# A change to a kernel

A Trainium2 kernel in raw Bass. Each change is traced through the code before it is run; then its result is given, and at the end why.

## The inputs

From the reference program:

~~~python
kernel_name = 'mk_flamingo_gated_d2_seqx_r4_3807a4'
~~~

The reference program's inputs, by name, type and shape:

~~~text
x: float32 [16, 256, 256]
ctx_1024: float32 [16, 256, 256]
g_xattn: float32 [2]
g_ffn: float32 [2]
L0_xattn_Wq: float32 [256, 256]
L0_xattn_bq: float32 [256]
L0_xattn_Wk: float32 [256, 256]
L0_xattn_bk: float32 [256]
L0_xattn_Wv: float32 [256, 256]
L0_xattn_bv: float32 [256]
L0_xattn_Wo: float32 [256, 256]
L0_xattn_bo: float32 [256]
L0_ffn_gate_w: float32 [8, 256]
L0_ffn_w1: float32 [8, 256, 896]
L0_ffn_w2: float32 [8, 896, 256]
L0_ffn_w3: float32 [8, 256, 896]
L1_xattn_Wq: float32 [256, 256]
L1_xattn_bq: float32 [256]
L1_xattn_Wk: float32 [256, 256]
L1_xattn_bk: float32 [256]
L1_xattn_Wv: float32 [256, 256]
L1_xattn_bv: float32 [256]
L1_xattn_Wo: float32 [256, 256]
L1_xattn_bo: float32 [256]
L1_ffn_router_weight: float32 [16, 256]
L1_ffn_e_bias: float32 [16]
L1_ffn_gate_w: float32 [16, 128, 256]
L1_ffn_up_w: float32 [16, 128, 256]
L1_ffn_down_w: float32 [16, 256, 128]
L1_ffn_sh_gate_w: float32 [256, 256]
L1_ffn_sh_up_w: float32 [256, 256]
L1_ffn_sh_down_w: float32 [256, 256]
~~~

## The kernel

This version passes the check below. Parts that the changes do not touch are left out, as marked.

~~~python
import math
from contextlib import ExitStack
import numpy as np
import concourse.bass as bass
from concourse import mybir
F32 = mybir.dt.float32
F16 = mybir.dt.float16
U32 = mybir.dt.uint32
ACT = mybir.ActivationFunctionType
ALU = mybir.AluOpType
AX = mybir.AxisListType
P = 128
D = 256
KT = D // P
B, S = 16, 256
TT = S // P
NT = B * TT
# ... lines 18 to 20 left out
H, DH = 16, 16
SLOT = 32
GH = P // SLOT
G = H // GH
EPS = 1e-5
def flamingo_kernel(nc, a, out):
# ... lines 27 to 30 left out
    def hold(eng, counter, value):
        eng.wait_ge(counter, value)
# ... lines 33 to 44 left out
    psum = nc.alloc_psum_tensor("ps", [P, 8, 512], F32)
# ... lines 46 to 78 left out
    def layernorm_scale(tag):
        ve = sem(f"{tag}_var_eps")
        sq = sem(f"{tag}_sqrt")
        ch = sem(f"{tag}_rstd_chain")
        with nc.Block() as block:
            @block.vector
            def _(dve):
# ... lines 86 to 95 left out
                ):
                    step().then_inc(ch, 1)
                    n += 1
                    dve.wait_ge(ch, n)
# ... lines 100 to 103 left out
    PER = dict(xn=1, tx=1, tc=1, kp=1, qp=1, vp=1, k1t=1, q1t=1, k2t=1, q2t=2, sc=8, mx=8, av=4, ot=2, ont=1, y=1,
               xh=1, ch=1, kh=1, qh=1, vv=1, k1=1, q1=1, k2=1, ex=8, take=2, oh=1,
               xl=1, cl=1, kl=1, ql=1, q2=2, max=8, rd=2, on=2, ol=1, xnew=1, st=2, agg=2,
               krot=1, qrot=1, kf=1, qf=1, kdup=1, qdup=1, mask=8)
    rope_only = ("krot", "qrot", "kf", "qf")
    asem = {k: sem("a_" + k) for k in PER}
    ctx_in = [sem("a_ctx_in0"), sem("a_ctx_in1")]
    def attention(L):
# ... lines 112 to 114 left out
        causal_band = L == 1
        SPAN = 3 * P if causal_band else 2 * S
        xin = sb("ctx_in", [P, 2, TT, D], F32)
        xn = sb("xn", [P, 2, TT, D], F32)
        xT = sb("xT", [P, 2, KT, S], F16)
        cT = sb("cT", [P, 2, KT, S], F16)
        wk = sb("wk", [P, 2, KT, D], F16)
        wq = sb("wq", [P, 2, KT, D], F16)
        wv = sb("wv", [P, 2, KT, D], F16)
        wo = sb("wo", [P, 2, KT, D], F16)
        bk = sb("bk", [P, D], F16)
        bq = sb("bq", [P, D], F16)
        bo = sb("bo", [P, D], F16)
        ones = sb("ones", [P, P], F16)
        kT1 = sb("kT1", [P, TT, H, SLOT], F16)
        kT2 = sb("kT2", [P, TT, H, SLOT], F16)
        qT1 = sb("qT1", [P, TT, H, SLOT], F16)
        qT2 = sb("qT2", [P, 2, TT, H, SLOT], F16)
# ... lines 133 to 141 left out
        oT = sb("oT", [P, 2, KT, S], F16)
        stt = sb("row_stats", [P, TT, 6], F32)
        if causal_band:
            kf = sb("k_rotated", [P, TT, D], F32)
            kr = sb("k_swapped", [P, TT, D], F32)
            qf = sb("q_rotated", [P, TT, D], F32)
# ... lines 148 to 186 left out
        with nc.Block() as block:
            @block.sync
            def _(sp):
                for i, k in enumerate(("wk", "wq", "wv", "wo")):
                    width = 2 * D if i < 2 else D
                    sp.dma_start(wld[:, i, :, 0:width], a[f"L{L}_{k}"].rearrange("p k n -> p k n")).then_inc(wl[i], 16)
                for i, k in enumerate(("bk", "bq")):
                    sp.dma_start(bcol[:, i, :], a[f"L{L}_{k}"]).then_inc(bl, 16)
                for p0 in (0, SLOT):
                    sp.dma_start(brow[p0:p0 + 1, :], a[f"L{L}_bo"]).then_inc(bl, 16)
                sp.dma_start(bvc[:, :], a[f"L{L}_bv"]).then_inc(bl, 16)
# ... lines 198 to 204 left out
            def _(pool):
# ... lines 206 to 208 left out
                pool.memset(ones[:, :], 1.0).then_inc(b_set, 1)
# ... lines 210 to 252 left out
            def _(act):
                A = nc.scalar.activation
                act.wait_ge(bl, 16 * 5)
                A(brep[:, :, :, :], bcol[:, :, :].unsqueeze(3).broadcast_to([P, 2, G, P]), ACT.Copy).then_inc(b_rep, 1)
                for i in range(4):
# ... lines 258 to 261 left out
                    src = heads16[i] if i < 2 else plain[i - 2]
# ... lines 263 to 267 left out
                    else:
                        A(dst, src, ACT.Copy).then_inc(w_hi, 1)
                act.wait_ge(b_set, 1)
                act.wait_ge(b_T, 1)
                for i, t in enumerate((bk, bq)):
                    A(by_head(bhi[:, i, :]), bias_rows[i], ACT.Copy)
                    A(by_head(t[0:1, :]), bias_rows[i][0:1], ACT.Copy)
                act.wait_ge(bo_sum, 1)
                A(bo[0:1, :], brow[0:1, :], ACT.Copy)
                A(bhi[SLOT:SLOT + 1, 2, :], brow[SLOT:SLOT + 1, :], ACT.Copy).then_inc(b_hi, 1)
                if causal_band:
                    act.wait_ge(r_T, 1)
                    for i, t in enumerate((cos, sin)):
                        A(t[:, :, :], psum[:, 1, i * 2 * P:(i + 1) * 2 * P].rearrange("p (t n) -> p t n", t=TT)[:, :, 0:DH],
                          ACT.Copy)
            @block.vector
            def _(dve):
                V = nc.vector
                dve.wait_ge(wl[3], 16)
                V.tensor_scalar(wld[:, 3, :, 0:D], wld[:, 3, :, 0:D], gate[:, 2 * L:2 * L + 1], None, ALU.mult)\
                 .then_inc(w_sc, 1)
                for i in range(4):
                    dve.wait_ge(w_hi, i + 1)
                    src = heads16[i] if i < 2 else plain[i - 2]
                    if i < 2:
                        for c in range(KT):
                            V.tensor_tensor(split[i][:, 1, c], src[:, c], split[i][:, 0, c], ALU.subtract)
                    else:
                        V.tensor_tensor(split[i][:, 1], src, split[i][:, 0], ALU.subtract)
                dve.wait_ge(bl, 16 * 5)
                dve.wait_ge(bo_mm, 1)
                for p0 in (0, SLOT):
                    row = brow[p0:p0 + 1, :]
                    last = V.scalar_tensor_tensor(row, row, gate[p0:p0 + 1, 2 * L:2 * L + 1],
# ... lines 302 to 304 left out
                for i, t in enumerate((bk, bq)):
                    V.tensor_tensor(by_head(t[SLOT:SLOT + 1, :]), bias_rows[i][SLOT:SLOT + 1],
                                    by_head(bhi[SLOT:SLOT + 1, i, :]), ALU.subtract)
                V.tensor_tensor(bo[SLOT:SLOT + 1, :], brow[SLOT:SLOT + 1, :], bhi[SLOT:SLOT + 1, 2, :], ALU.subtract)
        pro.close()
        waited_for = {}
        def need(eng, name, m, k=0):
            if 0 <= m < B:
                value = (m if name in rope_only else B * L + m) * PER[name] + k + 1
                if waited_for.get((eng, name), 0) < value:
                    waited_for[eng, name] = value
                    eng.wait_ge(asem[name], value)
        def need_latest(eng, *events):
            for name, m, k in events:
                if 0 <= m < B:
                    need(eng, name, m, k)
                    return
# ... lines 322 to 326 left out
        with nc.Block() as block:
            @block.sync
            def _(sp):
                for m in range(B):
                    need(sp, "tc", m - 2)
                    sp.dma_start(xin[:, m % 2, :, :], ctx_dram[m, :, :, :]).then_inc(ctx_in[m % 2], 16)
            @block.tensor
            def _(pe):
                mm = nc.tensor.matmul
                def input_transposes(m, bank, src, counter):
                    for c in range(KT):
                        for t in range(TT):
# ... lines 339 to 355 stand in the diff
                            last = nc.tensor.transpose(
                                half16[bank - 4][:, i * S + t * P:i * S + (t + 1) * P],
                                src[:, t, g * GH:(g + 1) * GH, :].rearrange("p h r -> p (h r)"), ident16[:, :])
                    last.then_inc(asem[counter], 1)
                def scores_and_maxima(i, s):
                    scoring, maxing = 0 <= i < B, 0 <= i + 1 < B
                    g, jp = step(s)
                    ja = [2 * jp, 2 * jp + 1]
                    jb = [2 * (1 - jp), 2 * (1 - jp) + 1]
                    u, w_ = i % 3, (i + 1) % 3
                    if scoring:
                        need(pe, "k1", i)
                        need(pe, "q1", i)
                        need(pe, "k2", i)
                        need(pe, "q2", i, g // 2)
                        need_latest(pe, ("ex", i, s - 1) if s else ("ex", i - 1, 7))
                    if maxing:
                        need(pe, "k1", i + 1)
                        need(pe, "q1", i + 1)
                        need_latest(pe, ("max", i + 1, s - 1) if s else ("max", i, 7))
                        if causal_band:
                            for b_ in range(2):
                                mm(MX[:, b_, 0:SPAN], ident16[:, :], masks[:, :], start=True, stop=False)
                    def score(kt, second):
                        q0 = kt * P if causal_band else 0
                        c0 = kt * S
                        for b_, j in enumerate(ja):
                            r = slice(j * SLOT, (j + 1) * SLOT)
                            lhs, rhs = (K2[:, u], Q2[:, :, :]) if second else (K1[:, u], Q1[:, u])
                            last = mm(SC[:, b_, c0:c0 + S - q0], lhs[r, g, kt * P:(kt + 1) * P], rhs[r, g, q0:S],
                                      start=not second, stop=second, tile_position=(j * SLOT, 0))
                        if kt == TT - 1 and second:
                            last.then_inc(asem["sc"], 1)
                    def maximum(t):
                        k1_ = (t + 1) * P if causal_band else S
                        c0 = t * P if causal_band else t * S
                        for b_, j in enumerate(jb):
                            r = slice(j * SLOT, (j + 1) * SLOT)
                            last = mm(MX[:, b_, c0:c0 + k1_], Q1[r, w_, g, t * P:(t + 1) * P], K1[r, w_, g, 0:k1_],
                                      start=not causal_band, stop=t == TT - 1 or not causal_band, tile_position=(j * SLOT, 0))
                        if t == TT - 1:
                            last.then_inc(asem["mx"], 1)
# ... lines 398 to 404 left out
                def values(i, g):
                    need(pe, "mask", i, 2 * g + 1)
                    need(pe, "vv", i)
                    need_latest(pe, ("take", i, g // 2 - 1) if g >= 2 else ("take", i - 1, 1))
                    for kt in range(TT):
                        q0 = kt * P if causal_band else 0
                        for j in range(GH):
                            last = mm(psum[j * SLOT:(j + 1) * SLOT, 6, (g % 2) * S + q0:(g % 2 + 1) * S],
                                      v[:, i % 4, kt, g * GH + j, :], pr[:, g % 2, j, kt * S:(kt + 1) * S - q0],
                                      start=kt == 0, stop=kt == TT - 1, tile_position=(0, j * SLOT))
                    last.then_inc(asem["av"], 1)
                def tokens_of_o(m, t):
                    need(pe, "take", m, 1)
                    if t:
                        need(pe, "on", m, 0)
                    else:
                        need(pe, "xnew", m - 1)
                    for g in range(G):
                        last = nc.tensor.transpose(psum[:, 7, g * P:(g + 1) * P], o[:, g, t * P:(t + 1) * P],
                                                   ident32[:, :])
                    last.then_inc(asem["ot"], 1)
                def columns_of_o(m):
                    need(pe, "on", m, 1)
                    for c in range(KT):
                        for t in range(TT):
# ... lines 430 to 465 stand in the diff
                                need(pe, "k1", i + 2)
# ... lines 467 to 472 stand in the diff
                                need_latest(pe, ("cl", i + 3, 0), ("q2", i, 1), ("vv", i + 2, 0))
                                slot_transposes(5, kT2, range(G), "k2t")
                            if x3:
# ... lines 476 to 512 stand in the diff
                def exp(i, s):
                    g, jp = step(s)
                    need(act, "sc", i, s)
                    need_latest(act, ("av", i, g - 2) if g >= 2 else ("av", i - 1, g + 2))
                    A(pr[:, g % 2, 2 * jp:2 * jp + 2, :], SC[:, :, 0:SPAN], ACT.Exp,
                      scale=1.0 / math.sqrt(DH)).then_inc(asem["ex"], 1)
                def upper(dst, bank, counter):
                    A(dst, psum[:, bank, :].rearrange("p (c s) -> p c s", c=KT), ACT.Copy).then_inc(asem[counter], 1)
                def heads_of(t):
                    return t.rearrange("p t (h d) -> p (t h) d", d=DH)
                def slots_of(t):
                    return t.rearrange("p t h r -> p (t h) r")
                def take(m, k):
                    need(act, "av", m, 2 * k + 1)
                    need(act, "ot", m - 1, 1)
# ... lines 528 to 546 stand in the diff
                             .then_inc(asem["k1"], 1)
                        if s == 2:
                            if x3:
                                need(act, "tc", i + 3)
                                need(act, "vp", i + 2)
                                upper(cT[:, 0], 5, "ch")
                            if x2:
                                need(act, "q1t", i + 2)
                                A(Q1[:, (i + 2) % 3], half16[0].rearrange("p (g s) -> p g s", g=G), ACT.Copy)\
                                 .then_inc(asem["q1"], 1)
                        if s == 3 and x2:
                            need(act, "k2t", i + 2)
                            A(K2[:, (i + 2) % 3], half16[1].rearrange("p (g s) -> p g s", g=G), ACT.Copy)\
                             .then_inc(asem["k2"], 1)
                        if s == 4:
                            if x3 and not causal_band:
# ... lines 563 to 571 stand in the diff
                                A(slots_of(kT1)[:, :, 0:DH], heads_of(kf), ACT.Copy).then_inc(asem["kh"], 1)
                            if x3 and not causal_band:
                                need(act, "qp", i + 3)
# ... lines 575 to 594 stand in the diff
                    need(pool, "tx", m - 2)
                    for t in range(TT):
                        nt = m * TT + t
                        last = pool.tensor_scalar(xn[:, m % 2, t, :], x[:, nt, :], rstd[:, nt:nt + 1],
                                                  nmr[:, nt:nt + 1], ALU.mult, ALU.add)
                    last.then_inc(asem["xn"], 1)
                def mask(i, s):
                    g, jp = step(s)
                    need(pool, "ex", i, s)
                    blocks = pr[:, g % 2, 2 * jp:2 * jp + 2, :].rearrange("p j (b n) -> p j b n", n=P)
                    if causal_band:
# ... lines 606 to 609 left out
                        nc.gpsimd.affine_select(one, one, [[0, 2], [-1, P]], ALU.is_ge, 0.0, base=0,
                                                channel_multiplier=1).then_inc(asem["mask"], 1)
                    else:
                        two = blocks[:, :, 0:4:3, :]
                        pool.tensor_tensor(two, two, half[:, :].unsqueeze(1).unsqueeze(1).broadcast_to([P, 2, 2, P]),
                                           ALU.mult).then_inc(asem["mask"], 1)
                kslots = [t.rearrange("p t h r -> p (t h) r") for t in (kT1, kT2)]
                def copies_of_k(m):
                    need(pool, "kh", m)
                    need(pool, "k1t", m - 1)
                    pool.tensor_copy(kslots[0][:, :, DH:SLOT], kslots[0][:, :, 0:DH]).then_inc(asem["kdup"], 1)
                    if causal_band:
                        need(pool, "k2t", m - 1)
                        pool.tensor_tensor(kslots[1][:, :, 0:DH], kf[:, :, :].rearrange("p t (h d) -> p (t h) d", d=DH),
                                           kslots[0][:, :, 0:DH], ALU.subtract).then_inc(asem["kl"], 1)
                def copies_of_q(m):
                    need(pool, "qh", m)
                    need(pool, "q2t", m - 2, 1)
                    first = qT1[:, :, :, :].rearrange("p t h r -> p (t h) r")
                    second = qT2[:, m % 2].rearrange("p t h r -> p (t h) r")
                    pool.tensor_copy(second[:, :, 0:DH], first[:, :, 0:DH]).then_inc(asem["qdup"], 1)
                    if causal_band:
                        pool.tensor_tensor(first[:, :, DH:SLOT], qf[:, :, :].rearrange("p t (h d) -> p (t h) d", d=DH),
                                           first[:, :, 0:DH], ALU.subtract).then_inc(asem["ql"], 1)
# ... lines 634 to 641 stand in the diff
                        x3 = 0 <= i + 3 < B
# ... lines 643 to 655 stand in the diff
                def maximum(m, s):
                    g, jp = step(s)
                    need(dve, "mx", m, s)
                    h0 = g * GH + 2 * (1 - jp)
                    if causal_band:
                        for t in range(TT):
                            last = V.tensor_reduce(qT2[:, m % 2, t, h0:h0 + 2, DH], MX[:, :, t * P:(2 * t + 1) * P],
                                                   AX.X, ALU.max, negate=True)
                    else:
                        last = V.tensor_reduce(qT2[:, m % 2, :, h0:h0 + 2, DH].rearrange("p t h -> p h t"),
                                               MX.rearrange("p h (t k) -> p h t k", t=TT), AX.X, ALU.max, negate=True)
                    last.then_inc(asem["max"], 1)
                def lower(dst, bank, hi, counter):
                    V.tensor_tensor(dst, psum[:, bank, :].rearrange("p (c s) -> p c s", c=KT), hi, ALU.subtract)\
                     .then_inc(asem[counter], 1)
                def rotate(m, bank, f_, r_, proj, counter):
                    need(dve, proj, m)
                    by_head = psum[:, bank, :].rearrange("p (t h d) -> p t h d", t=TT, d=DH)
# ... lines 674 to 680 left out
                    V.tensor_tensor(r4[:, :, :, h8:DH], by_head[:, :, :, 0:h8], table(sin, h8, DH), ALU.mult)\
                     .then_inc(asem[counter], 1)
                def reciprocals(m, t):
                    need(dve, "ot", m, t)
                    heads = psum[:, 7, :].rearrange("p (h r) -> p h r", r=SLOT)
                    V.reciprocal(rd[:, t, :], heads[:, :, DH]).then_inc(asem["rd"], 1)
                def normalise(m, t):
                    heads = psum[:, 7, :].rearrange("p (h r) -> p h r", r=SLOT)
                    need(dve, "rd", m, t)
                    V.tensor_tensor(on[:, t, :].rearrange("p (h d) -> p h d", h=H), heads[:, :, 0:DH],
                                    rd[:, t, :].unsqueeze(2).broadcast_to([P, H, DH]), ALU.mult)\
                     .then_inc(asem["on"], 1)
                def take_q2(m, k, bank):
                    need(dve, "q2t", m, k)
                    need(dve, "sc", m - 1, 4 * k + 3)
                    V.tensor_copy(Q2[:, 2 * k:2 * k + 2, :], half16[bank - 4][:, 0:2 * S]
                                  .rearrange("p (g s) -> p g s", g=2)).then_inc(asem["q2"], 1)
# ... lines 698 to 737 stand in the diff
                                need(dve, "kh", i + 3)
                                need(dve, "k2t", i + 2)
# ... lines 740 to 756 stand in the diff
                            V.tensor_tensor(both, psum[:, 7, :].rearrange("p (t d) -> p t d", t=TT), both, ALU.add)\
                             .then_inc(asem["xnew"], 1)
        stack.close()
    def moe0():
        E0, F0 = 8, 896
        FT = F0 // P
        ROWS = B * CAP
        CH = 256
        NC = ROWS // CH
        CT = CH // P
        STEPS = E0 * NC
# ... lines 768 to 779 left out
        xn = rb("xn", [P, NT, D], F32)
        xT = rb("xT32", [P, KT, RT * P], F32)
# ... lines 782 to 792 left out
        oh = rb("one_hot", [P, 2, RT, E0], F32)
# ... lines 794 to 813 left out
        ch = sem("m0_chain")
# ... lines 815 to 825 left out
        with nc.Block() as block:
# ... lines 827 to 864 left out
            def _(act):
                def take(n):
                    act.wait_ge(xT_done, n + 1)
                    if n:
                        act.wait_ge(lg_done, n)
                    nc.scalar.activation(xT[:, :, :], psum[:, 0:4, :].rearrange("p b s -> p (b s)")
                                         .rearrange("p (c s) -> p c s", c=KT), ACT.Copy).then_inc(xT_out, 1)
# ... lines 872 to 888 left out
            def _(dve):
                V = nc.vector
                def normalise(n):
                    for t in range(RT):
                        nt = n * RT + t
                        last = V.tensor_scalar(xn[:, nt, :], x[:, nt, :], mv[:, nt, 0:1], rstd[:, nt:nt + 1],
                                               ALU.subtract, ALU.mult)
                    last.then_inc(xn_ready, 1)
                steps = 0
                def link(ins):
                    nonlocal steps
                    steps += 1
                    ins.then_inc(ch, 1)
                    dve.wait_ge(ch, steps)
                normalise(0)
                for n in range(RG):
# ... lines 905 to 928 left out
                    V.tensor_tensor(msk[:, :, :], oh[:, 0, :, :], oh[:, 1, :, :], ALU.add).then_inc(m_ready, 1)
# ... lines 930 to 961 left out
        xT = fb("xT", [P, 2, 2, KT, ROWS], F16)
# ... lines 963 to 983 left out
        with nc.Block() as block:
            @block.sync
            def _(sp):
                for counter, number in ((w_loaded, 48), (w_hi, 3), (w_lo, 3), (rows_in, 16), (rT_done, 1),
                                        (xT_hi, 1), (xT_lo, 1), (h_done, FT), (s_done, FT), (g_done, FT), (hh, FT),
                                        (hl, FT), (y_done, 1), (y_out, 1), (y_free, 1)):
                    sp.sem_inc(counter, number)
        def both_(eng, prepare, compute, e, u, c, n):
            compute(u, c, n, lambda: prepare(e + 1, 1 - u, c, n + NC))
        with nc.Block() as block:
# ... lines 994 to 1014 left out
            def _(pe):
                mm = nc.tensor.matmul
# ... lines 1017 to 1076 left out
            def _(act):
                A = nc.scalar.activation
                def prepare(e, u, c, q):
                    act.wait_ge(rT_done, q + 2)
                    A(xT[:, u, 0, :, bass.ds(c * CH, CH)], psum[:, 3, :].rearrange("p (c s) -> p c s", c=KT),
                      ACT.Copy).then_inc(xT_hi, 1)
                def weights(e, u):
                    for m in range(3):
                        act.wait_ge(w_loaded, (e + 2) * 48)
                        A(wh[:, u, 0, m, :], wl[:, m, :], ACT.Copy).then_inc(w_hi, 1)
                def compute(u, c, n, fill):
                    for f_ in range(FT):
                        act.wait_ge(h_done, (n + 1) * FT + f_ + 1)
                        act.wait_ge(g_done, (n + 1) * FT + f_ - 1)
                        A(hsb[:, f_ % 2, :], psum[:, f_ % 3, 0:CH], ACT.Silu).then_inc(s_done, 1)
                        upper(n, f_)
                    fill()
                def upper(n, f_):
                    act.wait_ge(g_done, (n + 1) * FT + f_ + 1)
                    if f_ == 0:
                        act.wait_ge(y_done, n + 1)
                    A(hT[:, 0, f_, :], hp[:, f_ % 2, :], ACT.Copy).then_inc(hh, 1)
# ... lines 1099 to 1114 left out
            def _(dve):
                V = nc.vector
                def prepare(e, u, c, q):
                    dve.wait_ge(xT_hi, q + 2)
                    V.tensor_tensor(xT[:, u, 1, :, bass.ds(c * CH, CH)],
                                    psum[:, 3, :].rearrange("p (c s) -> p c s", c=KT),
                                    xT[:, u, 0, :, bass.ds(c * CH, CH)], ALU.subtract).then_inc(xT_lo, 1)
# ... lines 1122 to 1126 left out
                def lower(n, f_):
                    dve.wait_ge(hh, (n + 1) * FT + f_ + 1)
                    V.tensor_tensor(hT[:, 1, f_, :], hp[:, f_ % 2, :], hT[:, 0, f_, :], ALU.subtract).then_inc(hl, 1)
# ... lines 1130 to 1162 left out
        with nc.Block() as block:
            @block.sync
            def _(sp):
                for counter, number in ((gi_ready, 1), (used, NB * 2 * TT), (st_chain, 5)):
                    sp.sem_inc(counter, number)
# ... lines 1168 to 1197 left out
    def moe1():
# ... lines 1199 to 1217 left out
        xn = rb("xn", [P, 2, RT, D], F32)
        xT = rb("xT32", [P, KT, RT * P], F32)
# ... lines 1220 to 1236 left out
        oh = rb("one_hot", [P, RT, K1, E1], F32)
# ... lines 1238 to 1251 left out
        ch = sem("m1_chain")
# ... lines 1253 to 1263 left out
        with nc.Block() as block:
# ... lines 1265 to 1296 left out
            def _(act):
                A = nc.scalar.activation
                n_ = NE // NL
                for c in range(NL):
                    act.wait_ge(w_loaded, 16 * (c + 1))
                    A(wh[:, 0, c * n_:(c + 1) * n_, :], wl[:, :, :], ACT.Copy).then_inc(w_hi, 1)
                for n in range(RG):
# ... lines 1304 to 1306 left out
                    A(xT[:, :, :], transposed, ACT.Copy).then_inc(xT_out, 1)
                    A(xTa[:, 0, :, n * RT * P:(n + 1) * RT * P], transposed, ACT.Copy).then_inc(xT_hi, 1)
# ... lines 1309 to 1314 left out
            def _(dve):
# ... lines 1316 to 1322 left out
                def link(ins):
                    nonlocal steps
                    steps += 1
                    ins.then_inc(ch, 1)
                    dve.wait_ge(ch, steps)
                def normalise(n):
                    if n > 1:
                        dve.wait_ge(xT_done, n - 1)
                    for t in range(RT):
                        nt = n * RT + t
                        last = V.tensor_scalar(xn[:, n % 2, t, :], x[:, nt, :], mv[:, nt, 0:1], rstd[:, nt:nt + 1],
                                               ALU.subtract, ALU.mult)
                    last.then_inc(xn_ready, 1)
# ... lines 1336 to 1402 left out
        with nc.Block() as block:
            @block.sync
            def _(sp):
                for counter, number in ((h_done, 3), (s_done, 3), (g_done, 3), (hh, 3), (hl, 3), (y_done, 3),
                                        (y_add, 3 * CT)):
                    sp.sem_inc(counter, number)
# ... lines 1409 to 1419 left out
        with nc.Block() as block:
            @block.tensor
            def _(pe):
                mm = nc.tensor.matmul
                def wt(half, e, m):
# ... lines 1425 to 1448 left out
            def _(act):
                A = nc.scalar.activation
                def head(c, e, u, n):
                    act.wait_ge(h_done, n + 4)
                    act.wait_ge(g_done, n + 1)
                    A(hsb[:, u, :], psum[:, 2 * u, :], ACT.Silu).then_inc(s_done, 1)
                    act.wait_ge(g_done, n + 4)
                    act.wait_ge(y_done, n + 1)
                    A(hT[:, u, 0, :], hp[:, u, :], ACT.Copy).then_inc(hh, 1)
# ... lines 1458 to 1499 left out
def _constants():
# ... lines 1501 to 1514 left out
    k2 = np.zeros((2, GH, SLOT, GH, G, S), np.float16)
# ... lines 1516 to 1522 left out
    for L in range(2):
# ... lines 1524 to 1542 left out
    for L in range(2):
# ... lines 1544 to 1576 left out
~~~

## The check

Each version is built for the chip and then run in the instruction-level simulator with its race detector on. The run must end, and the outputs must be finite and agree with the reference within bounds. A version can fail by a data race, a semaphore race, a deadlock, NaN or inf, wrong values, a read of memory that it has not written, or a refusal by the build. The simulator fills memory that was never written with NaN and refuses most reads of bytes that still belong to an earlier tile.

## Change 1, to the kernel above

~~~diff
--- before.py
+++ after.py
@@ -339,17 +339,17 @@
                             last = nc.tensor.transpose(psum[:, bank, c * S + t * P:c * S + (t + 1) * P],
                                                        src[:, m % 2, t, c * P:(c + 1) * P], ident32[:, :])
                     last.then_inc(asem[counter], 1)
-                def project(bank, src, wt, bias, counter):
-                    for t in range(TT):
-                        k = 0
-                        for c in range(KT):
-                            for xs_, ws_ in ((0, 0), (0, 1), (1, 0)):
-                                last = mm(psum[:, bank, t * D:(t + 1) * D], src[:, xs_, c, t * P:(t + 1) * P],
-                                          wt[:, ws_, c, :], start=k == 0, stop=bias is None and k == 5)
-                                k += 1
-                        if bias is not None:
-                            last = mm(psum[:, bank, t * D:(t + 1) * D], ones[:, :], bias[:, :], start=False, stop=True)
-                    last.then_inc(asem[counter], 1)
+                def project(t, bank, src, wt, bias, counter):
+                    k = 0
+                    for c in range(KT):
+                        for xs_, ws_ in ((0, 0), (0, 1), (1, 0)):
+                            last = mm(psum[:, bank, t * D:(t + 1) * D], src[:, xs_, c, t * P:(t + 1) * P],
+                                      wt[:, ws_, c, :], start=k == 0, stop=bias is None and k == 5)
+                            k += 1
+                    if bias is not None:
+                        last = mm(psum[:, bank, t * D:(t + 1) * D], ones[:, :], bias[:, :], start=False, stop=True)
+                    if t == TT - 1:
+                        last.then_inc(asem[counter], 1)
                 def slot_transposes(bank, src, groups, counter):
                     for i, g in enumerate(groups):
                         for t in range(TT):
@@ -430,36 +430,32 @@
                             last = nc.tensor.transpose(psum[:, 7, c * S + t * P:c * S + (t + 1) * P],
                                                        on[:, t, c * P:(c + 1) * P], ident32[:, :])
                     last.then_inc(asem["ont"], 1)
-                for i in range(-3, B + 1):
+                for i in range(-4, B + 1):
                     for s in range(8):
                         scores_and_maxima(i, s)
-                        x3, x2, x0 = 0 <= i + 3 < B, 0 <= i + 2 < B, 0 <= i < B
-                        o1 = 0 <= i - 1 < B
+                        x4, x3, x2 = 0 <= i + 4 < B, 0 <= i + 3 < B, 0 <= i + 2 < B
+                        x1, x0, o1 = 0 <= i + 1 < B, 0 <= i < B, 0 <= i - 1 < B
                         if s == 0:
-                            if x3:
-                                need(pe, "xn", i + 3)
-                                need(pe, "q2", i, 0)
-                                input_transposes(i + 3, 4, xn, "tx")
+                            if x0:
+                                need(pe, "max", i, 7)
+                                need(pe, "qdup", i)
+                                need_latest(pe, ("vv", i + 3, 0), ("k2", i + 2, 0), ("q2", i - 1, 1))
+                                slot_transposes(5, qT2[:, i % 2], (2, 3), "q2t")
                             if o1:
                                 values(i - 1, 3)
                         if s == 1:
-                            if x0:
-                                need(pe, "max", i, 7)
-                                need(pe, "qdup", i)
-                                need_latest(pe, ("vv", i + 2, 0), ("q2", i - 1, 1))
-                                slot_transposes(5, qT2[:, i % 2], (2, 3), "q2t")
+                            if o1:
+                                tokens_of_o(i - 1, 0)
+                            if x3:
+                                pe.wait_ge(ctx_in[(i + 3) % 2], 16 * (B // 2 * L + (i + 3) // 2 + 1))
+                                need_latest(pe, ("q2", i, 1), ("vv", i + 2, 0))
+                                input_transposes(i + 3, 5, xin, "tc")
                             if x2:
                                 need(pe, "kh", i + 2)
                                 need(pe, "kdup", i + 2)
                                 need_latest(pe, ("xl", i + 3, 0), ("q2", i, 0))
                                 slot_transposes(4, kT1, range(G), "k1t")
-                            if o1:
-                                tokens_of_o(i - 1, 0)
                         if s == 2:
-                            if x3:
-                                pe.wait_ge(ctx_in[(i + 3) % 2], 16 * (B // 2 * L + (i + 3) // 2 + 1))
-                                need_latest(pe, ("q2", i, 1), ("vv", i + 2, 0))
-                                input_transposes(i + 3, 5, xin, "tc")
                             if x2:
                                 need(pe, "qh", i + 2)
                                 need(pe, "ql", i + 2)
@@ -467,6 +463,8 @@
                                 slot_transposes(4, qT1, range(G), "q1t")
                             if x0:
                                 values(i, 0)
+                            if o1:
+                                tokens_of_o(i - 1, 1)
                         if s == 3:
                             if x2:
                                 need(pe, "kl", i + 2)
@@ -476,37 +474,47 @@
                                 need(pe, "ch", i + 3)
                                 need(pe, "cl", i + 3)
                                 need_latest(pe, ("q1", i + 2, 0), ("xl", i + 3, 0))
-                                project(4, cT, wk, bk, "kp")
+                                for t in range(TT):
+                                    project(t, 4, cT, wk, bk, "kp")
+                        if s == 4:
                             if o1:
-                                tokens_of_o(i - 1, 1)
-                        if s == 4:
+                                columns_of_o(i - 1)
+                            if x0:
+                                values(i, 1)
                             if x3:
                                 need(pe, "xh", i + 3)
                                 need(pe, "xl", i + 3)
                                 need_latest(pe, ("k2", i + 2, 0), ("cl", i + 3, 0))
-                                project(5, xT, wq, bq, "qp")
-                            if x0:
-                                values(i, 1)
-                            if o1:
-                                columns_of_o(i - 1)
+                                project(0, 5, xT, wq, bq, "qp")
                         if s == 5:
-                            if 0 <= i + 1 < B:
+                            if x3:
+                                project(1, 5, xT, wq, bq, "qp")
+                            if x1:
                                 need(pe, "max", i + 1, 3)
                                 need(pe, "qdup", i + 1)
-                                need(pe, "krot" if causal_band else "kl", i + 3)
-                                need(pe, "q1", i + 2)
-                                need(pe, "q2", i, 0)
+                                need_latest(pe, ("krot" if causal_band else "kl", i + 3, 0), ("q1", i + 2, 0), ("q2", i, 0))
                                 slot_transposes(4, qT2[:, (i + 1) % 2], (0, 1), "q2t")
-                        if s == 6:
-                            if x3:
-                                need(pe, "qrot" if causal_band else "ql", i + 3)
-                                project(5, cT, wv, None, "vp")
-                            if x0:
-                                values(i, 2)
                             if o1:
                                 need(pe, "oh", i - 1)
                                 need(pe, "ol", i - 1)
-                                project(7, oT, wo, bo, "y")
+                                project(0, 7, oT, wo, bo, "y")
+                        if s == 6:
+                            if x0:
+                                values(i, 2)
+                            if x3:
+                                need(pe, "qrot" if causal_band else "ql", i + 3)
+                                project(0, 5, cT, wv, None, "vp")
+                        if s == 7:
+                            if o1:
+                                project(1, 7, oT, wo, bo, "y")
+                            if x3:
+                                project(1, 5, cT, wv, None, "vp")
+                            if x4:
+                                need(pe, "xn", i + 4)
+                                need(pe, "q2", i + 1, 0)
+                                need(pe, "q1", i + 2)
+                                need(pe, "krot" if causal_band else "kl", i + 3)
+                                input_transposes(i + 4, 4, xn, "tx")
             @block.scalar
             def _(act):
                 A = nc.scalar.activation
@@ -528,19 +536,14 @@
                     A(o[:, 2 * k:2 * k + 2, :], psum[:, 6, :].rearrange("p (g s) -> p g s", g=2), ACT.Copy)\
                      .then_inc(asem["take"], 1)
                 bank_of = {b_: psum[:, b_, :].rearrange("p (a d) -> p a d", d=DH) for b_ in (4, 5)}
-                for i in range(-3, B + 1):
+                for i in range(-4, B + 1):
                     for s in range(8):
                         if 0 <= i < B:
                             exp(i, s)
-                        x3, x2, x0 = 0 <= i + 3 < B, 0 <= i + 2 < B, 0 <= i < B
-                        o1 = 0 <= i - 1 < B
-                        if s == 0:
-                            if x3:
-                                need(act, "tx", i + 3)
-                                need(act, "qp", i + 2)
-                                upper(xT[:, 0], 4, "xh")
-                            if o1:
-                                take(i - 1, 1)
+                        x4, x3, x2 = 0 <= i + 4 < B, 0 <= i + 3 < B, 0 <= i + 2 < B
+                        x0, o1 = 0 <= i < B, 0 <= i - 1 < B
+                        if s == 0 and o1:
+                            take(i - 1, 1)
                         if s == 1 and x2:
                             need(act, "k1t", i + 2)
                             A(K1[:, (i + 2) % 3], half16[0].rearrange("p (g s) -> p g s", g=G), ACT.Copy)\
@@ -563,9 +566,13 @@
                                 need(act, "kp", i + 3)
                                 need(act, "k1t", i + 2)
                                 A(slots_of(kT1)[:, :, 0:DH], bank_of[4], ACT.Copy).then_inc(asem["kh"], 1)
+                            if o1:
+                                need(act, "ont", i - 1)
+                                need(act, "y", i - 2)
+                                upper(oT[:, 0], 7, "oh")
+                        if s == 5:
                             if x0:
                                 take(i, 0)
-                        if s == 5:
                             if x3 and causal_band:
                                 need(act, "kf", i + 3)
                                 need(act, "k1t", i + 2)
@@ -575,20 +582,21 @@
                                 need(act, "q1t", i + 2)
                                 need(act, "qdup", i + 2)
                                 A(slots_of(qT1)[:, :, 0:DH], bank_of[5], ACT.Copy).then_inc(asem["qh"], 1)
-                            if o1:
-                                need(act, "ont", i - 1)
-                                need(act, "y", i - 2)
-                                upper(oT[:, 0], 7, "oh")
-                        if s == 7 and x3:
-                            if causal_band:
-                                need(act, "qf", i + 3)
-                                need(act, "q1t", i + 2)
-                                need(act, "qdup", i + 2)
-                                A(slots_of(qT1)[:, :, 0:DH], heads_of(qf), ACT.Copy).then_inc(asem["qh"], 1)
-                            need(act, "vp", i + 3)
-                            need(act, "av", i - 1, 3)
-                            A(v[:, (i + 3) % 4].rearrange("p t h r -> p (t h) r")[:, :, 0:DH], bank_of[5], ACT.Copy)\
-                             .then_inc(asem["vv"], 1)
+                        if s == 6 and x3 and causal_band:
+                            need(act, "qf", i + 3)
+                            need(act, "q1t", i + 2)
+                            need(act, "qdup", i + 2)
+                            A(slots_of(qT1)[:, :, 0:DH], heads_of(qf), ACT.Copy).then_inc(asem["qh"], 1)
+                        if s == 7:
+                            if x3:
+                                need(act, "vp", i + 3)
+                                need(act, "av", i - 1, 3)
+                                A(v[:, (i + 3) % 4].rearrange("p t h r -> p (t h) r")[:, :, 0:DH], bank_of[5],
+                                  ACT.Copy).then_inc(asem["vv"], 1)
+                            if x4:
+                                need(act, "tx", i + 4)
+                                need(act, "qp", i + 3)
+                                upper(xT[:, 0], 4, "xh")
             @block.gpsimd
             def _(pool):
                 def norm(m):
@@ -634,8 +642,7 @@
                 def sums(m, f_, r_, rot, ready):
                     need(pool, rot, m)
                     pool.tensor_tensor(f_[:, :, :], f_[:, :, :], r_[:, :, :], ALU.add).then_inc(asem[ready], 1)
-                norm(0)
-                for i in range(-3, B + 1):
+                for i in range(-4, B + 1):
                     for s in range(8):
                         if 0 <= i < B:
                             mask(i, s)
@@ -643,13 +650,14 @@
                         if s == 4 and x3 and causal_band:
                             sums(i + 3, kf, kr, "krot", "kf")
                         if s == 5 and x3:
-                            copies_of_k(i + 3)
                             if causal_band:
                                 sums(i + 3, qf, qr, "qrot", "qf")
-                        if s == 6 and 0 <= i + 4 < B:
-                            norm(i + 4)
-                        if s == 7 and x3:
-                            copies_of_q(i + 3)
+                            copies_of_k(i + 3)
+                        if s == 6:
+                            if 0 <= i + 4 < B:
+                                norm(i + 4)
+                            if x3:
+                                copies_of_q(i + 3)
             @block.vector
             def _(dve):
                 V = nc.vector
@@ -698,40 +706,39 @@
                 bank_of = {b_: psum[:, b_, :].rearrange("p (a d) -> p a d", d=DH) for b_ in (4, 5)}
                 slots = {k: t[:, :, :, :].rearrange("p t h r -> p (t h) r")
                          for k, t in (("k1", kT1), ("k2", kT2), ("q1", qT1))}
-                for i in range(-3, B + 2):
+                for i in range(-4, B + 2):
                     for s in range(8):
-                        x3, x2, x0 = 0 <= i + 3 < B, 0 <= i + 2 < B, 0 <= i < B
-                        o1 = 0 <= i - 1 < B
+                        x3, x1, x0 = 0 <= i + 3 < B, 0 <= i + 1 < B, 0 <= i < B
+                        o1, o2 = 0 <= i - 1 < B, 0 <= i - 2 < B
                         if s == 2 and o1:
-                            reciprocals(i - 1, 0)
-                        if s == 4 and o1:
+                            normalise(i - 1, 0)
+                        if s == 3 and o1:
                             reciprocals(i - 1, 1)
-                        if 0 <= i + 1 < B:
+                        if x1:
                             maximum(i + 1, s)
-                        if s == 0:
-                            if x3:
-                                need(dve, "xh", i + 3)
-                                lower(xT[:, 1], 4, xT[:, 0], "xl")
-                            if 0 <= i - 2 < B:
+                        if s == 0 and x3:
+                            need(dve, "xh", i + 3)
+                            lower(xT[:, 1], 4, xT[:, 0], "xl")
+                        if s == 1:
+                            if x0:
+                                take_q2(i, 1, 5)
+                            if o2:
                                 need(dve, "xnew", i - 2)
                                 for t in range(TT):
                                     V.bn_stats(stt[:, t, :], x[:, (i - 2) * TT + t, :]).then_inc(asem["st"], 1)
-                        if s == 1:
-                            if x0:
-                                take_q2(i, 1, 5)
-                            if 0 <= i - 2 < B:
+                            if o1:
+                                reciprocals(i - 1, 0)
+                        if s == 2 and x3:
+                            need(dve, "ch", i + 3)
+                            lower(cT[:, 1], 5, cT[:, 0], "cl")
+                        if s == 3:
+                            if o1:
+                                normalise(i - 1, 1)
+                            if o2:
                                 for t in range(TT):
                                     need(dve, "st", i - 2, t)
                                     V.bn_aggr(mv[:, (i - 2) * TT + t, :], stt[:, t, :]).then_inc(asem["agg"], 1)
-                        if s == 2:
-                            if o1:
-                                normalise(i - 1, 0)
-                            if x3:
-                                need(dve, "ch", i + 3)
-                                lower(cT[:, 1], 5, cT[:, 0], "cl")
                         if s == 4:
-                            if o1:
-                                normalise(i - 1, 1)
                             if x3 and causal_band:
                                 rotate(i + 3, 4, kf, kr, "kp", "krot")
                             if x3 and not causal_band:
@@ -740,17 +747,17 @@
                                 V.tensor_tensor(slots["k2"][:, :, 0:DH], bank_of[4], slots["k1"][:, :, 0:DH],
                                                 ALU.subtract).then_inc(asem["kl"], 1)
                         if s == 5:
+                            if o1:
+                                need(dve, "oh", i - 1)
+                                lower(oT[:, 1], 7, oT[:, 0], "ol")
                             if x3 and causal_band:
                                 rotate(i + 3, 5, qf, qr, "qp", "qrot")
                             if x3 and not causal_band:
                                 need(dve, "qh", i + 3)
                                 V.tensor_tensor(slots["q1"][:, :, DH:SLOT], bank_of[5], slots["q1"][:, :, 0:DH],
                                                 ALU.subtract).then_inc(asem["ql"], 1)
-                            if 0 <= i + 1 < B:
-                                take_q2(i + 1, 0, 4)
-                        if s == 6 and o1:
-                            need(dve, "oh", i - 1)
-                            lower(oT[:, 1], 7, oT[:, 0], "ol")
+                        if s == 6 and x1:
+                            take_q2(i + 1, 0, 4)
                         if s == 7 and o1:
                             need(dve, "y", i - 1)
                             both = x[:, (i - 1) * TT:i * TT, :]
~~~

### Trace

Step 1. The hunks, in diff order.
- `project` gains an argument `t`. It issues one 256-column half of a bank per call, and increments only at `t == TT - 1`.
- The PE loop starts at -4. Its `q2t` for groups (2,3), into bank 5, moves from s1 to s0 with a new `need_latest` list. `tc` moves from s2 to s1, ahead of `k1t`. `tokens_of_o` moves within s1 and from s3 to s2. `columns_of_o` goes first in s4. `qp`, `vp` and `y` are split over two steps. `tx` moves to s7 of the previous trip. The `q2t` for groups (0,1) gets a `need_latest` in place of three needs.
- On ACT, `xh` moves to s7 for i+4, `oh` to s4, `take(i,0)` to s5, and the causal `qh` to s6.
- On Pool, the preset `norm(0)` is replaced by trip -4. `sums` of q now precedes `copies_of_k`, and `copies_of_q` moves to s6.
- On DVE, reciprocals, normalise, bn_stats/bn_aggr, `ol` and `take_q2(i+1,0)` are reordered.

Step 2. `project`. With TT = 2, t=0 issues six or seven matmuls and no increment, and t=1 ends with one increment of 1. PER is 1 for kp, qp, vp and y, so counts are unchanged. Each half starts its own group with `start=k == 0` in columns 0..255 or 256..511. The groups are still sequential in their bank, and half 0 is complete before half 1 clears bits. Splitting across steps matters if another bank 5 or 7 write falls between the halves. For `qp`, between s4 and s5, come scores and maxima, whose banks `SC` and `MX` are defined in left-out lines. For `vp`, between s6 and s7, the only visible addition is `y` in bank 7. For `y`, between s5 and s6/s7, come `values` in bank 6 and `vp` in bank 5. Nothing intrudes.

Step 3. Start of trip -4, L=0. PE s7 has x4 (m=0): it waits xn(0), while q2(-3), q1(-2) and kl(-1) are out of range and skipped. Pool trip -4 s6 runs `norm(0)`, whose tx(-2) is skipped, so xn reaches 1. PE issues tx(0). ACT s7 waits tx(0), skips qp(-1), and produces xh(0). The removed preset `norm(0)` is therefore supplied by the trip.

Step 4. Trip -3. DVE s0 gives xl(0). PE s1 waits ctx_in[0] at 16 and gives tc(0). ACT s2 gives ch(0) and DVE s2 gives cl(0). PE s3 waits ch, cl and xl, then gives kp(0). ACT s4 gives kh(0) and DVE s4 gives kl(0). PE s4/s5 gives qp(0), then ACT qh(0) and DVE ql(0). PE s6 waits ql(0); vp(0) finishes in s7. Then tx(1) needs kl(0) and xn(1), both available. ACT s7 waits vp(0) and increments `vv` to 1, so vv(m) belongs to ACT trip m-3, step 7.

Step 5. Trips -2 and -1 likewise: vv(1) comes at trip -2 s7 and vv(2) at trip -1 s7. In trip -2, the s1 `need_latest(("q2", i, 1), ("vv", i + 2, 0))` skips q2(-2,1) and asks vv(0), which was made one trip earlier. In trip -1, PE issues mx(0,s) and DVE follows with max(0,s). PE s5 waits max(0,3), qdup(0) and kl(2). Here kl(2) comes from DVE s4 after ACT kh(2), whose kp(2) is from PE s3. The `q2t` (0,1) goes out and DVE s6 gives q2(0,0). PE s7 needs xn(3), q2(0,0), q1(1) and kl(2), all available. The prologue drains.

Step 6. Does the reduced wait at s5 leave bank 4 unprotected? It asks kl(i+3) only. kl(i+3) reads bank 4 after kp(i+3), and kp was issued behind `need_latest(("q1", i + 2, 0), ...)`. ACT's kh read is waited on by DVE before kl. The q1 and kh reads are therefore both behind it. For q2(i,0), tx(i+3) of the previous trip's s7 waited for it. The order holds.

Step 7. Trip 0, PE s0. `scores_and_maxima(0, 0)` needs k1(0), q1(0), k2(0) and q2(0,0), all met, plus ("ex", -1, 7), which is skipped. It also needs k1(1), q1(1) and max(0,7), met by DVE trip -1 s7. Matmuls for sc(0,0) and mx(1,0) are issued. Then comes the new block:
`need(pe, "max", i, 7)` met; `need(pe, "qdup", i)` met;
`need_latest(pe, ("vv", i + 3, 0), ("k2", i + 2, 0), ("q2", i - 1, 1))`.
Is vv(3) in the past? `need_latest` takes the first event with 0 <= m < B and returns. m = 3 is in range, so the value is (16*0 + 3)*1 + 0 + 1 = 4. `waited_for` holds at most the value of vv(1) for this engine here, so the wait is emitted: a_vv >= 4.

Step 8. Who brings a_vv to 4? The visible producer is ACT, `if s == 7:` / `if x3:` / `need(act, "vp", i + 3)`, which for m=3 is ACT trip 0, step 7. It needs vp(3), incremented by `project(1, 5, cT, wv, None, "vp")` at PE trip 0 s7. That instruction is behind the wait in the same PE program. ACT is also stopped earlier: trip 0 s1 begins `exp(0, 1)` with `need(act, "sc", i, s)`, and sc(0,1) is PE trip 0 s1, again behind the wait. At that point a_vv is 3.

Step 9. Could an extra or initial increment of `vv` save it? `values(i, g)` needs vv(i) as m+1, and the passing formula counts one per m with PER vv=1. An extra increment on a left-out line would let those waits pass before the data, so the counting leaves no room for one. In the removed code the same block sat in s1 with ("vv", i + 2, 0), made in ACT trip i-1. The new index moves the target to the end of the current trip. The fallback ("k2", i + 2, 0) would also be future, since k2(i+2) is ACT trip i s3, reached at i=13, where vv(16) is out of range.

Step 10. Remaining places, briefly. Pool s6 `copies_of_q(i+3)` needs q2t(i+1,1), now PE trip i+1 s0, and it precedes mask(i,7). PE wants mask(i,7) in `values(i-1, 3)` only after that q2t, so no cycle comes from this alone. `oh` at ACT s4 needs ont from PE s4, which is first there and needs on(.,1) from DVE s3. `take(i,0)` at s5 needs av(i,1), from PE s4. The DVE s1 bn_stats needs xnew(i-2), from DVE trip i-1 s7. No earlier fault appears in trips -4 to -1.

Step 11. Weighing. The wait for a_vv >= 4 at PE trip 0 s0 is certain on every schedule. PE waits on ACT's vv(3), which waits on PE's own later vp(3) and on scores 1 to 7. It is met in the first attention layer, before any output exists, and no race was found before it. The forecast is a hang.

Verdict before the run: it deadlocks (chance of passing: 3 in 100).

### Result

The version deadlocked.

~~~text
DeadlockException: Deadlock detected!
simulate(): machine quiescent with 33 timeline(s) still parked — deadlock:
  core 0 I-286: parked on SemWait { wait: SyncWait { sync_type: semaphore, id: 106, ant_name: Some("a_tc"), wait_mode: sem_ge_imm, wait_value: Some(4), wait_reg: None }, receive_overhead_ns: 0 }
  core 0 I-4821: parked on SemWait { wait: SyncWait { sync_type: semaphore, id: 114, ant_name: Some("a_sc"), wait_mode: sem_ge_imm, wait_value: Some(2), wait_reg: None }, receive_overhead_ns: 8 }
  core 0 I-5482: parked on SemWait { wait: SyncWait { sync_type: semaphore, id: 113, ant_name: Some("a_q2t"), wait_mode: sem_ge_imm, wait_value: Some(2), wait_reg: None }, receive_overhead_ns: 35 }
[cut]
~~~

## Trying a fix

Steps 7 and 8 found it: `a_q2t` >= 2, `a_sc` >= 2 and `a_tc` >= 4 are DVE, ACT and SP waiting behind the tensor engine's wait for vv(3). The wait must name bank 5's readers one trip earlier: vv(i+2), else k2(i+1).

~~~diff
--- before.py
+++ after.py
@@ -440,5 +440,5 @@
                                 need(pe, "max", i, 7)
                                 need(pe, "qdup", i)
-                                need_latest(pe, ("vv", i + 3, 0), ("k2", i + 2, 0), ("q2", i - 1, 1))
+                                need_latest(pe, ("vv", i + 2, 0), ("k2", i + 1, 0), ("q2", i - 1, 1))
                                 slot_transposes(5, qT2[:, i % 2], (2, 3), "q2t")
                             if o1:
~~~

At s0, vv(i+2) is already due from ACT trip i-1, step 7. At i=14 the last reader of bank 5 is k2(15), and at i=15 it is q2(14,1), so each wait covers the bank's last use. No count changes. Pool's `copies_of_q` still needs this transpose, but vv does not need mask(i-1,7), so no cycle shows. The risk left is a second fault in the reordered steps or on a left-out line. Chance of passing: 88 in 100.

The patched version passed the check.

The pass confirms that the misdated entries of this one `need_latest` list were the only fault the check meets; the patched version was not run on a chip. The patch cures the fault: the transpose stays in s0, and nothing of the change is given up. The fallback in the same list, `("k2", i + 2, 0)`, had the same slip, as step 9 says, and the patch redates it too. One detail of the cause is false: `a_q2t` >= 2 is Pool's wait, in `need(pool, "q2t", m - 2, 1)`; DVE stops earlier, at `maximum(1, 1)`. The tensor engine's own wait on `a_vv` is not among the printed lines of the message; it follows from the code, and the pass of the patch bears it out.

## Why change 1 failed

The semaphore arithmetic in the code decides the case: `need_latest` waits for its first in-range event alone, so that event must not depend on later work in the waiting queue. Before the change the list named vv(i+2), finished a trip earlier.

A chip would hang too: the wait cannot be met by construction, and the Trainium skill's page on debugging hangs names unsatisfiable semaphore waits as a cause.

The trace in hindsight. The forecast was right, and steps 7 and 8 decided it.

Two details are false, and neither touches the verdict. Step 5 says that the prologue drains, but Pool parks in trip -1, s6, at `copies_of_q(2)`, which needs q2t(0,1) from PE trip 0, s0. Step 10 pairs mask(i,7) with `values(i-1, 3)`; that call needs mask(i-1,7), and mask(i,7) is wanted by `values(i, 3)` in PE trip i+1.

Step 9 excluded an unseen extra increment of `vv` by counting, without seeing the left-out lines; the hang and the one-line repair settle that doubt. Step 10's doubt about `copies_of_q` is settled too, since the patched version keeps that order. Step 2 rested partly on the left-out definitions of `SC` and `MX`; the pass supports it.

To carry over. When software-pipelined work moves to another step of the trip, recompute which trip and step produce each event in its `need_latest` list. The first in-range event must be produced without anything issued later on the waiting queue.
